# A change to a kernel

A Trainium2 kernel in raw Bass. Each change is traced through the code before it is run; then its result is given, and at the end why.

## The inputs

From the reference program:

~~~python
kernel_name = 'mk_seq_postln_d1_jaxref_r8_1f3d50'
~~~

The reference program's inputs, by name, type and shape:

~~~text
L0_attn_x: float32 [1, 2048, 128]
L0_attn_Wq: float32 [128, 1024]
L0_attn_Wk: float32 [128, 1024]
L0_attn_Wv: float32 [128, 256]
L0_attn_Wa: float32 [128, 8]
L0_attn_Wb: float32 [128, 8]
L0_attn_Wg: float32 [128, 256]
L0_attn_Wo: float32 [256, 128]
L0_attn_A_log: float32 [8]
L0_attn_dt_bias: float32 [8]
L0_attn_conv_q: float32 [1024, 4]
L0_attn_conv_k: float32 [1024, 4]
L0_attn_conv_v: float32 [256, 4]
L0_attn_o_norm_w: float32 [32]
L0_ffn_k0: bool [256, 512]
L0_ffn_k1: bool [512, 512]
L0_ffn_k2: bool [512, 128]
L0_ffn_s0: float32 []
L0_ffn_s1: float32 []
L0_ffn_s2: float32 []
~~~

## The kernel

This version passes the check below. Parts that the changes do not touch are left out, as marked.

~~~python
from contextlib import ExitStack
import concourse.bass as bass
from concourse import mybir
F32 = mybir.dt.float32
F16 = mybir.dt.float16
U8 = mybir.dt.uint8
ALU = mybir.AluOpType
ACT = mybir.ActivationFunctionType
AX = mybir.AxisListType
P = 128
C = 64
B = 32
GT = 512
TPG = GT // P
CPG = GT // C
# ... lines 16 to 18 left out
EARLY = 36
LN_EXP = "natural_log_exp_and_others"
LN2 = 0.6931471805599453
def weave(a, b):
    at = sorted([((k + 0.5) / len(a), 0, k) for k in range(len(a))] + [((k + 0.5) / len(b), 1, k) for k in range(len(b))])
    return [(a, b)[which][k] for _, which, k in at]
def order(groups, heads):
    def project(s):
        if s >= groups:
            return []
        out = []
        for i in range(2 * heads):
            out += [("begin", s, i), ("proj", s, i)]
            if i >= 2:
                out.append(("norm2", s, i - 2))
# ... lines 34 to 77 stand in the diff
                  k0, k1, k2, s0, s1, s2, out):
    T, D = x.shape
    H = A_log.shape[0]
    VD = Wv.shape[1] // H
    HV = H * VD
    F = k1.shape[0]
    assert D == P and Wq.shape[1] == H * P and HV == 2 * P and F == 4 * P and T % GT == 0
    NT = T // P
    NG = T // GT
    NP = 2 * H + 2
    HH = H // 2
    steps = order(NG, H)
# ... lines 90 to 99 stand in the diff
            return ctx.enter_context(nc.sbuf_tensor(name, shape, dt))
        def sem(name):
            return ctx.enter_context(nc.semaphore(name))
        bank = [ctx.enter_context(nc.psum_tensor(f"bank{i}", [P, 512], F32)) for i in range(8)]
        proj_bank, ring_bank, norm_bank = bank[0:2], (bank[2], bank[3], bank[6]), bank[7]
        read_ps = bank[4][:, 0:HV]
        state_ps = bank[4][:, HV:2 * HV]
# ... lines 107 to 115 left out
        wg = sb("wg", [P, HV])
        wab = sb("wab", [P, 2 * H])
        wo = sb("wo", [P, 2, P])
# ... lines 119 to 121 left out
        s_in = sb("s_in", [P, 3])
        s_work = sb("s_work", [P, 6])
        w0 = sb("w0", [P, F], F16)
        w1 = sb("w1", [P, 4, F], F16)
        w2 = sb("w2", [P, 4, P], F16)
# ... lines 127 to 131 left out
        kq = [sb(f"kq{i}", [P, H, TPG, 4 * C]) for i in range(2)]
# ... lines 133 to 143 left out
        unit = sb("unit", [P, B, B])
# ... lines 145 to 149 left out
        gate = [sb(f"gate{i}", [P, TPG, HV]) for i in range(2)]
        keyd = sb("keyd", [P, 2, H, P])
        state = sb("state", [P, 2, HV])
# ... lines 153 to 156 left out
        sol = sb("sol", [P, HV])
        o_t = sb("o_t", [P, TPG, HV])
# ... lines 159 to 183 left out
        k0_raw = k_raw[:, 0:2 * F].rearrange("p (a f) -> p a f", a=2)
        k1_raw = k_raw[:, 2 * F:6 * F].rearrange("p (a f) -> p a f", a=4)
        k2_raw = k_raw[:, 6 * F:6 * F + 4 * P].rearrange("p (a f) -> p a f", a=4)
# ... lines 187 to 189 left out
        w0_raw = amat[:, 3, :, :].rearrange("p h t -> p (h t)").bitcast(F16).rearrange("p (a f) -> p a f", a=2)
        scratch = nc.dram_tensor("scratch", (2, 2, P, B * B), F32, kind="Internal").ap()
        ld_x = [sem(f"ld_x{q}") for q in range(4)]
        ld_taps = [sem(f"ld_taps{q}") for q in range(5)]
        ld_w, ld_small, ld_mlp = sem("ld_w"), sem("ld_small"), sem("ld_mlp")
        consts = sem("consts")
        pool_done = sem("pool_done")
        dve_done = sem("dve_done")
        act_done = sem("act_done")
        xt_ps, xt_done = sem("xt_ps"), sem("xt_done")
# ... lines 200 to 206 stand in the diff
        rows_done = sem("rows_done")
        n2_max, log_done, norms_done, cneg_done = sem("n2_max"), sem("log_done"), sem("norms_done"), sem("cneg_done")
        gate_act, gate_done = sem("gate_act"), sem("gate_done")
# ... lines 210 to 216 stand in the diff
        keyd_done = sem("keyd_done")
        read_done, gp_step, rhs_done = sem("read_done"), sem("gp_step"), sem("rhs_done")
        solve_done, sol_done, state_mm, state_done, stateg_done = (sem("solve_done"), sem("sol_done"),
                                                                   sem("state_mm"), sem("state_done"),
                                                                   sem("stateg_done"))
        outs_done, o_done = sem("outs_done"), sem("o_done")
        rms_step, rms_ln, rms_done, o_ready = sem("rms_step"), sem("rms_ln"), sem("rms_done"), sem("o_ready")
        ot_done, ln_step, ln_ln, rstd_done, xn_done = (sem("ot_done"), sem("ln_step"),
                                                                sem("ln_ln"), sem("rstd_done"), sem("xn_done"))
        xh_done, xlo_done, h_hi, h_lo = sem("xh_done"), sem("xlo_done"), sem("h_hi"), sem("h_lo")
        y_step, y_ln, y_rstd, fin_done = sem("y_step"), sem("y_ln"), sem("y_rstd"), sem("fin_done")
        xres_in = [sem(f"xres_in{i}") for i in range(2)]
        stored = [sem(f"stored{i}") for i in range(2)]
        NCONST = 12
        N_SMALL, N_W, N_MLP = 9, 3, 3
# ... lines 232 to 241 left out
        def wait_ring(eng, step):
            eng.wait_ge(ring_done, ring_use[step] + 1)
            return ring_bank[ring_use[step] % 3]
        def bank_read(step):
            name, s, i = step
            tile = TPG * s + i
            return {"logs": (n2_max, s + 1), "gate": (gate_act, TPG // 2 * s + i + 1),
# ... lines 249 to 255 stand in the diff
        def _(sp):
            for q in range(4):
                sp.dma_start(x_in[:, 4 * q:4 * q + 4, :],
                             x[4 * q * P:(4 * q + 4) * P, :].rearrange("(n p) d -> p n d", p=P)).then_inc(ld_x[q], 16)
            sp.dma_start(wab[:, 0:H], Wa).then_inc(ld_small, 16)
            sp.dma_start(wab[:, H:2 * H], Wb).then_inc(ld_small, 16)
# ... lines 262 to 267 stand in the diff
            n = HH * P * TAPS
            for half in range(2):
                for w, conv in enumerate((conv_k, conv_q)):
                    sp.dma_start(taps_qk[:, w, half * n:(half + 1) * n],
# ... lines 272 to 284 stand in the diff
                    u = (4 * j + b) * H
                    sp.dma_start(scratch[0, s % 2, u:u + H, :].rearrange("h (i t) -> i h t", t=B),
                                 nmat[b * B:(b + 1) * B, j, :, b % 2 * B:(b % 2 + 1) * B]).then_inc(unit_out, 16)
            for name, s, i in steps:
                if name == "scores" and i % 2:
                    to_units(s, i // 2)
# ... lines 291 to 326 stand in the diff
            def then_next(ins):
                n_done[0] += 1
                ins.then_inc(pool_done, 1)
                pool.wait_ge(pool_done, n_done[0])
# ... lines 331 to 354 left out
            for a in range(2):
                half = slice(C * a, C * a + C)
                for w in range(2):
                    last = nc.gpsimd.tensor_copy(tri_kq[half, a, w, :], tri[half, :])
                if a == 0:
                    then_next(last)
            last.then_inc(consts, 1)
# ... lines 362 to 378 stand in the diff
                m, w = i // 2, i % 2
                pool.wait_ge(silu_done, NP * s + i + 1)
                if i >= 2:
                    pool.wait_ge(n2_done, 2 * H * s + i - 1)
                elif s > 0:
                    pool.wait_ge(ring_done, ring_use[("vals", s - 1, 1)] + 1)
# ... lines 385 to 388 left out
                nc.gpsimd.tensor_tensor(dst, src, src, ALU.mult).then_inc(sq_done, 1)
            def gates(s, jj):
                pool.wait_ge(gate_act, TPG // 2 * s + jj + 1)
                both = gate[s % 2][:, 2 * jj:2 * jj + 2, :].rearrange("p a (h v) -> p (a h) v", v=VD)
                nc.gpsimd.tensor_tensor(both, both, onw[:, :].unsqueeze(1).to_broadcast([P, 2 * H, VD]), ALU.mult
                                        ).then_inc(gate_done, 1)
            def decay(s, j):
# ... lines 396 to 401 stand in the diff
                pool.wait_ge(cneg_done, s + 1)
                if tile >= 2:
                    pool.wait_ge(scores_done, 2 * (tile - 1))
                    pool.wait_ge(dend_done, tile - 1)
                nc.gpsimd.tensor_tensor(dec[:, tile % 2], over(tile_heads(cneg, j), C),
                                        later[:, :].unsqueeze(1).to_broadcast([P, H, C]), ALU.add
                                        ).then_inc(dmask_done, 1)
            def stateg(c):
                if c > 0:
                    pool.wait_ge(state_done, c)
                nc.gpsimd.tensor_tensor(heads(state_g[:, :]), heads(state[:, c % 2, :]),
                                        over(tile_heads(decay_end[:, c % 2], c // 2), VD), ALU.mult
                                        ).then_inc(stateg_done, 1)
# ... lines 415 to 426 stand in the diff
        def _(act):
            nc.scalar.preload_act_table_set(LN_EXP)
# ... lines 429 to 431 left out
            act.wait_ge(ld_small, 16 * N_SMALL + 16)
            nc.scalar.activation(neg_a[:, :], neg_a[:, :], ACT.Exp).then_inc(ea_done, 1)
# ... lines 434 to 437 left out
            def cum():
# ... lines 439 to 441 left out
                nc.scalar.activation(decay_end[:, :, :], bank[6][:, 0:2 * P].rearrange("p (a n) -> p a n", a=2),
                                     ACT.Exp).then_inc(dg_done, 1)
            def proj(s, i):
# ... lines 445 to 452 left out
                if s >= 2:
                    act.wait_ge(read_done, CPG * (s - 1))
# ... lines 455 to 469 left out
            def logs(s):
# ... lines 471 to 482 left out
            def decay(s, j):
# ... lines 484 to 490 left out
            def cross1(s, j):
                tile = TPG * s + j
                ps = wait_ring(act, ("cross1", s, j))
                if tile >= 1:
                    act.wait_ge(ring_done, ring_use[("cross2", (tile - 1) // TPG, (tile - 1) % TPG)] + 1)
                for a in range(2):
                    rows = slice(C * a + B, C * a + C)
                    last = nc.scalar.activation(z21[rows], ps[rows, 0:HV].rearrange("p (h t) -> p h t", t=B), ACT.Copy)
                last.then_inc(z21_done, 1)
            def cross2(s, j):
                ps = wait_ring(act, ("cross2", s, j))
                for a in range(2):
                    rows = slice(C * a, C * a + B)
                    last = nc.scalar.activation(umat[rows, j, :, B:C],
                                                ps[rows, 0:HV].rearrange("p (h t) -> p h t", t=B), ACT.Copy,
                                                scale=-1.0)
                last.then_inc(u12_done, 1)
            def solve(s, i):
                c = CPG * s + i
                rows = slice(C * (c % 2), C * (c % 2) + C)
                act.wait_ge(solve_done, c + 1)
# ... lines 512 to 518 stand in the diff
                nc.scalar.activation(orms[:, :], oss[:, :], ACT.Ln, scale=1.0 / VD, bias=eps[:, 0:1]
# ... lines 520 to 540 stand in the diff
            def up(s, j):
                tile = TPG * s + j
                ps = wait_ring(act, ("up", s, j))
                if tile >= 1:
                    act.wait_ge(ring_done, ring_use[("mid", (tile - 1) // TPG, (tile - 1) % TPG)] + 1)
                nc.scalar.activation(h1[:, 0, :], ps[:, :], ACT.Relu).then_inc(h_hi, 1)
            def mid(s, j):
                tile = TPG * s + j
                ps = wait_ring(act, ("mid", s, j))
# ... lines 550 to 556 stand in the diff
                nc.scalar.activation(rstd[:, :], mv[:, 1:2], ACT.Ln, bias=eps[:, 0:1]).then_inc(y_ln, 1)
# ... lines 558 to 564 stand in the diff
                elif name == "cum":
                    cum()
                elif name in do:
                    do[name](s, i)
        @block.vector
        def _(dve):
            n_done = [0]
            def then_next(ins):
                n_done[0] += 1
                ins.then_inc(dve_done, 1)
                dve.wait_ge(dve_done, n_done[0])
            vec = nc.vector
            dve.wait_ge(ld_small, 16 * N_SMALL + 16)
# ... lines 578 to 585 left out
            vec.tensor_scalar(s_work[:, 5:6], s_work[:, 4:5], s_in[:, 2:3], None, ALU.mult).then_inc(sgn_done, 1)
# ... lines 587 to 594 left out
            for i in range(NP):
                m, w = i // 2, i % 2
                src = wqk_raw[:, w, m * P:(m + 1) * P] if m < H else wv_raw[:, w * P:(w + 1) * P]
                dve.wait_ge(ld_taps[2 * (m // HH) + w if m < H else 4], 16)
# ... lines 599 to 620 left out
            def logs(s):
# ... lines 622 to 636 left out
            def vals(s, jj):
# ... lines 638 to 645 left out
            def decay(s, j):
                tile = TPG * s + j
                ps = wait_ring(dve, ("decay", s, j))
                dve.wait_ge(dmask_done, tile + 1)
                vec.tensor_tensor(dec[:, tile % 2], ps[:, :].rearrange("p (h t) -> p h t", t=C),
                                             dec[:, tile % 2], ALU.add).then_inc(darg_done, 1)
            def scores(s, i):
                j, hh = i // 2, i % 2
                tile = TPG * s + j
                hs = slice(HH * hh, HH * hh + HH)
                ps = wait_ring(dve, ("scores", s, i))[:, :].rearrange("p (h w t) -> p h w t", w=2, t=C)
                dve.wait_ge(dec_done, tile + 1)
                if s >= 1:
                    dve.wait_ge(unit_out, 16 * 4 * TPG * s)
                    dve.wait_ge(ring_done, ring_use[("cross1", s - 1, TPG - 1)] + 1)
                    dve.wait_ge(outs_done, CPG * s)
                vec.tensor_tensor(nmat[:, j, hs, :], ps[:, :, 0, :], dec[:, tile % 2, hs, :], ALU.mult)
                vec.tensor_tensor(amat[:, j, hs, :], ps[:, :, 1, :], dec[:, tile % 2, hs, :],
                                             ALU.mult).then_inc(scores_done, 1)
            def invert(s, t):
                base = 63 * s
                if t == 1:
                    dve.wait_ge(unit_in, 16 * (s + 1))
                    vec.memset(unit[:, :, :].rearrange("p i t -> p (i t)")[:, 0:B * B:B + 1], 1.0).then_inc(inv_step, 1)
                dve.wait_ge(inv_step, base + 2 * t - 1)
                cut = prod[:, 0:t * t].rearrange("p (r i) -> p r i", i=t)
                vec.tensor_tensor(cut, unit[:, 0:t, 0:t], unit[:, 0:t, t].unsqueeze(1).to_broadcast([P, t, t]),
                                  ALU.mult).then_inc(inv_step, 1)
                dve.wait_ge(inv_step, base + 2 * t)
# ... lines 675 to 681 stand in the diff
                    rows = slice(C * a, C * a + B)
                    last = vec.transpose(t11[rows], umat[rows, j, :, 0:B])
                last.then_inc(t11_done, 1)
            def keys(s, i):
                j, hh = i // 2, i % 2
                tile = TPG * s + j
                ps = wait_ring(dve, ("keys", s, i))
                dve.wait_ge(dend_done, tile + 1)
                if tile >= 2:
                    dve.wait_ge(state_mm, 2 * (tile - 1))
# ... lines 692 to 695 left out
            def read(s, i):
                c = CPG * s + i
                a, tile = c % 2, c // 2
                rows = slice(C * a, C * a + C)
                dve.wait_ge(read_done, c + 1)
                k_rows = slice(C * (1 - a), C * (2 - a))
                vec.tensor_tensor(heads(gpk[rows, :]), heads(read_ps[k_rows, :]),
                                  over(tile_heads(decay_kq[k_rows, a], tile), VD), ALU.mult).then_inc(gp_step, 1)
                vec.tensor_tensor(heads(gpq[rows, :]), heads(read_ps[rows, :]),
                                  over(tile_heads(decay_kq[rows, a], tile), VD), ALU.mult).then_inc(gp_step, 1)
                dve.wait_ge(gp_step, 2 * c + 1)
                dve.wait_ge(nv_done, TPG // 2 * (s + 1))
                if c >= 2:
                    dve.wait_ge(solve_done, c - 1)
                vec.tensor_tensor(rhs[rows, :], nv[rows, tile % TPG, :], gpk[rows, :], ALU.subtract
                                  ).then_inc(rhs_done, 1)
            def new_state(s, i):
                c = CPG * s + i
                dve.wait_ge(state_mm, c + 1)
                dve.wait_ge(stateg_done, c + 1)
                vec.tensor_tensor(state[:, (c + 1) % 2, :], state_ps, state_g[:, :], ALU.add).then_inc(state_done, 1)
            def outs(s, i):
                c = CPG * s + i
                tile = c // 2
                rows = slice(C * (c % 2), C * (c % 2) + C)
                dve.wait_ge(outs_done, c + 1)
# ... lines 722 to 728 stand in the diff
                tile = TPG * s + j
                o = o_t[:, tile % TPG, :]
                dve.wait_ge(o_done, 2 * tile + 2)
                dve.wait_ge(norms_done, s + 1)
                vec.tensor_tensor(heads(o), heads(o), over(tile_heads(inv_q[s % 2], j), VD), ALU.mult
                                  ).then_inc(rms_step, 1)
                dve.wait_ge(rms_step, 3 * tile + 1)
                vec.tensor_tensor(osq[:, :], o, o, ALU.mult).then_inc(rms_step, 1)
                dve.wait_ge(rms_step, 3 * tile + 2)
# ... lines 738 to 743 stand in the diff
                vec.tensor_tensor(heads(o), heads(o), over(orms[:, :], VD), ALU.mult).then_inc(o_ready, 1)
            def layer_stats(src, step_sem, base):
                vec.bn_stats(stats[:, :], src).then_inc(step_sem, 1)
                dve.wait_ge(step_sem, base + 2)
# ... lines 748 to 766 stand in the diff
            def hidden(name, s, j, buf):
                ps = wait_ring(dve, (name, s, j))
                dve.wait_ge(h_hi, 2 * (TPG * s + j) + (2 if name == "mid" else 1))
                vec.scalar_tensor_tensor(out=buf[:, 1, :], in0=ps[:, :], scalar=0.0, in1=buf[:, 0, :],
                                                    op0=ALU.max, op1=ALU.subtract).then_inc(h_lo, 1)
            def down(s, j):
                tile = TPG * s + j
                ps = wait_ring(dve, ("down", s, j))
                vec.scalar_tensor_tensor(out=x3[:, :], in0=ps[:, 0:P], scalar=s_work[:, 5:6],
                                                    in1=xn[:, tile % 2, :], op0=ALU.mult, op1=ALU.add
# ... lines 777 to 782 stand in the diff
                    dve.wait_ge(stored[tile % 2], 16 * (tile // 2))
# ... lines 784 to 790 stand in the diff
                    logs(s)
                elif name == "cum":
                    cum()
                elif name in ("up", "mid"):
                    hidden(name, s, i, h1 if name == "up" else h2)
                elif name in do:
                    do[name](s, i)
        @block.tensor
        def _(pe):
            mm = nc.tensor.matmul
# ... lines 801 to 806 left out
            pe.wait_ge(ld_small, 16 * N_SMALL + 16)
# ... lines 808 to 813 left out
            def cum():
                pe.wait_ge(consts, 2)
                pe.wait_ge(g_done, 1)
# ... lines 817 to 823 left out
            def take_ring(step):
                n = ring_use[step]
                if n >= 3:
                    pe.wait_ge(*bank_read(ring_steps[n - 3]))
                elif n == 2:
                    pe.wait_ge(dg_done, 1)
                return ring_bank[n % 3]
# ... lines 831 to 851 left out
            def logs(s, _):
# ... lines 853 to 864 left out
            def vals(s, jj):
# ... lines 866 to 872 left out
            def decay(s, j):
# ... lines 874 to 877 left out
            def scores(s, i):
                j, hh = i // 2, i % 2
# ... lines 880 to 888 left out
                last.then_inc(ring_done, 1)
            def cross1(s, j):
# ... lines 891 to 897 left out
                last.then_inc(ring_done, 1)
            def cross2(s, j):
                ps = take_ring(("cross2", s, j))
                pe.wait_ge(z21_done, TPG * s + j + 1)
                for a in range(2):
                    src, dst = slice(C * a + B, C * a + C), slice(C * a, C * a + B)
                    for h in range(H):
                        last = mm(ps[dst, h * B:(h + 1) * B], z21[src, h, :], umat[src, j, h, B:C],
                                  start=True, stop=True)
                last.then_inc(ring_done, 1)
            def keys(s, i):
                j, hh = i // 2, i % 2
                ps = take_ring(("keys", s, i))
                for h in range(HH):
# ... lines 912 to 925 stand in the diff
                pe.wait_ge(rhs_done, c + 1)
                pe.wait_ge(u12_done, c // 2 + 1)
                if c >= 1:
                    pe.wait_ge(o_done, c)
                for h in range(H):
# ... lines 931 to 946 stand in the diff
                for h in range(H):
# ... lines 948 to 973 stand in the diff
                        last = mm(ps[:, cols], w0[:, cols], xh[:, part, :], start=(part == 0), stop=(part == 1))
                last.then_inc(ring_done, 1)
            def mid(s, j):
                ps = take_ring(("mid", s, j))
                pe.wait_ge(h_lo, 2 * (TPG * s + j) + 1)
                for f in range(4):
                    cols = slice(f * P, (f + 1) * P)
# ... lines 981 to 984 left out
                last.then_inc(ring_done, 1)
            def down(s, j):
                ps = take_ring(("down", s, j))
                pe.wait_ge(h_lo, 2 * (TPG * s + j) + 2)
                for k in range(4):
                    for part in range(2):
                        last = mm(ps[:, 0:P], h2[:, part, k * P:(k + 1) * P], w2[:, k, :],
# ... lines 992 to 999 stand in the diff
                elif name in do:
                    do[name](s, i)
_NAMES = ("L0_attn_x L0_attn_Wq L0_attn_Wk L0_attn_Wv L0_attn_Wa L0_attn_Wb L0_attn_Wg L0_attn_Wo L0_attn_A_log "
          "L0_attn_dt_bias L0_attn_conv_q L0_attn_conv_k L0_attn_conv_v L0_attn_o_norm_w L0_ffn_k0 L0_ffn_k1 "
          "L0_ffn_k2 L0_ffn_s0 L0_ffn_s1 L0_ffn_s2").split()
def kernel(**inputs):
# ... lines 1006 to 1010 left out
    for name in _NAMES:
# ... lines 1012 to 1017 left out
        args.append(nc.dram_tensor(f"in_{name}", a.shape, mybir.dt.from_np(a.dtype), kind="ExternalInput").ap())
    T, D = arrays["in_L0_attn_x"].shape
    args.append(nc.dram_tensor("out", (T, D), F32, kind="ExternalOutput").ap())
# ... lines 1021 to 1023 left out
~~~

## The check

Each version is built for the chip and then run in the instruction-level simulator with its race detector on. The run must end, and the outputs must be finite and agree with the reference within bounds. A version can fail by a data race, a semaphore race, a deadlock, NaN or inf, wrong values, a read of memory that it has not written, or a refusal by the build. The simulator fills memory that was never written with NaN and refuses most reads of bytes that still belong to an earlier tile.

## Change 1, to the kernel above

~~~diff
--- before.py
+++ after.py
@@ -34,44 +34,41 @@
         out += [("norm2", s, i) for i in (2 * heads - 2, 2 * heads - 1)]
         out += [(name, s, i) for i in (2 * heads, 2 * heads + 1) for name in ("begin", "proj")]
         return out + [("gate", s, jj) for jj in range(TPG // 2)]
-    def solve_for(s):
-        first = [("logs", s, 0)] + [("vals", s, jj) for jj in range(TPG // 2)]
-        for j in range(TPG):
-            first.append(("decay", s, j))
-            for hh in range(2):
-                first.append(("scores", s, 2 * j + hh))
-        first.append(("units", s, 0))
-        second = [("invert", s, t) for t in range(1, B)] + [("blocks", s, 0)]
-        third = []
-        for j in range(TPG):
-            third += [("turn", s, j), ("cross1", s, j), ("cross2", s, j)]
-        return first, second, third
-    def recur(s, cs):
-        out = []
-        for c in cs:
-            if c % 2 == 0:
-                out += [("keys", s, c), ("keys", s, c + 1)]
-            out += [("read", s, c), ("solve", s, c), ("state", s, c), ("outs", s, c)]
-        return out
-    def finish(s, j):
-        return [(name, s, j) for name in ("rms", "mix", "ln1", "up", "mid", "down")]
     def prepare(s):
         if s >= groups:
             return []
-        first, second, third = solve_for(s)
-        ahead = project(s + 1)[:EARLY]
+        first = [("logs", s, 0)] + [("vals", s, jj) for jj in range(TPG // 2)]
+        blocks = []
+        for j in range(TPG):
+            blocks.append(("decay", s, j))
+            for hh in range(2):
+                blocks.append(("scores", s, 2 * j + hh))
+        blocks.append(("units", s, 0))
         if s > 0:
-            first = first[:3] + weave(first[3:], finish(s - 1, TPG - 1))
-        return first + (weave(second, ahead) if ahead else second) + third
+            blocks = weave(blocks, finish(s - 1, TPG - 1))
+        invert = [("invert", s, t) for t in range(1, B)] + [("blocks", s, 0)]
+        return first + blocks + weave(invert, project(s + 1)[:EARLY])
+    def recur(s, j):
+        c = 2 * j
+        out = [("keys", s, c), ("keys", s, c + 1), ("read_half", s, c), ("read", s, c)]
+        if j == 0:
+            out += [("turn", s, 0), ("cross1", s, 0), ("cross2", s, 0)]
+        out += [("solve", s, c), ("state_half", s, c), ("state", s, c), ("outs", s, c)]
+        if j + 1 < TPG:
+            out += [("turn", s, j + 1), ("cross1", s, j + 1)]
+        out += [("read_half", s, c + 1), ("read", s, c + 1)]
+        if j + 1 < TPG:
+            out.append(("cross2", s, j + 1))
+        return out + [("solve", s, c + 1), ("state_half", s, c + 1), ("state", s, c + 1), ("outs", s, c + 1)]
+    def finish(s, j):
+        return [(name, s, j) for name in ("rms", "gated", "turn_o", "mix", "ln1", "split", "up", "mid", "down", "ln2")]
     steps = project(0) + [("cum", 0, 0)] + prepare(0)
     for s in range(groups):
         ahead = project(s + 1)[EARLY:]
         n = -(-len(ahead) // TPG)
         for j in range(TPG):
-            part = ahead[j * n:(j + 1) * n] + (finish(s, j - 1) if j else [])
-            if j and len(ahead):
-                part = weave(ahead[j * n:(j + 1) * n], finish(s, j - 1))
-            steps += weave(recur(s, (2 * j, 2 * j + 1)), part) if part else recur(s, (2 * j, 2 * j + 1))
+            part = weave(ahead[j * n:(j + 1) * n], finish(s, j - 1) if j else [])
+            steps += weave(recur(s, j), part)
         steps += prepare(s + 1)
     return steps + finish(groups - 1, TPG - 1)
 def post_ln_block(nc, x, Wq, Wk, Wv, Wa, Wb, Wg, Wo, A_log, dt_bias, conv_q, conv_k, conv_v, o_norm_w,
@@ -90,10 +87,8 @@
     ring_use = {}
     for st in steps:
         name, s, i = st
-        if name in ("logs", "gate", "vals", "decay", "scores", "cross1", "cross2", "keys", "mix", "ln1", "up", "mid", "down"):
+        if name in ("logs", "gate", "vals", "decay", "scores", "cross1", "cross2", "keys", "turn_o", "mix", "split", "up", "mid", "down"):
             ring_use[st] = len(ring_use)
-            if name == "mix":
-                ring_use[("mix2", s, i)] = len(ring_use)
     ring_steps = list(ring_use)
     with ExitStack() as ctx:
         def sb(name, shape, dt=F32):
@@ -200,7 +195,7 @@
         z_ps, cum_ps = sem("z_ps"), sem("cum_ps")
         mag_done, lnp_done, g_done, lnb_done, dg_done = (sem("mag_done"), sem("lnp_done"), sem("g_done"),
                                                          sem("lnb_done"), sem("dg_done"))
-        ea_done, mlpw_done, sgn_done = sem("ea_done"), sem("mlpw_done"), sem("sgn_done")
+        ea_done, mlpw_step, mlpw_done, sgn_done = sem("ea_done"), sem("mlpw_step"), sem("mlpw_done"), sem("sgn_done")
         proj_done, wtap_done = sem("proj_done"), sem("wtap_done")
         silu_done, sq_done, n2_done = sem("silu_done"), sem("sq_done"), sem("n2_done")
         ring_done = sem("ring_done")
@@ -210,7 +205,9 @@
         gtri_done, dmask_done, darg_done, dec_done, dend_done = (sem("gtri_done"), sem("dmask_done"),
                                                                  sem("darg_done"), sem("dec_done"), sem("dend_done"))
         scores_done = sem("scores_done")
-        unit_out, unit_in, block_out, block_in = sem("unit_out"), sem("unit_in"), sem("block_out"), sem("block_in")
+        unit_out, unit_in = sem("unit_out"), sem("unit_in")
+        block_out = [sem(f"block_out{j}") for j in range(TPG)]
+        block_in = [sem(f"block_in{j}") for j in range(TPG)]
         inv_step = sem("inv_step")
         t11_done, z21_done, u12_done, nv_done = sem("t11_done"), sem("z21_done"), sem("u12_done"), sem("nv_done")
         zero_done = sem("zero_done")
@@ -249,7 +246,7 @@
                     "vals": (nv_done, TPG // 2 * s + i + 1), "decay": (darg_done, tile + 1),
                     "scores": (scores_done, 2 * TPG * s + i + 1), "keys": (keyd_done, 2 * TPG * s + i + 1),
                     "cross1": (z21_done, tile + 1), "cross2": (u12_done, tile + 1),
-                    "mix": (ot_done, tile + 1), "mix2": (ln_step, 3 * tile + 1), "ln1": (xlo_done, tile + 1),
+                    "turn_o": (ot_done, tile + 1), "mix": (ln_step, 3 * tile + 1), "split": (xlo_done, tile + 1),
                     "up": (h_lo, 2 * tile + 1), "mid": (h_lo, 2 * tile + 2), "down": (y_step, 3 * tile + 1)}[name]
         block = ctx.enter_context(nc.Block())
         @block.sync
@@ -262,6 +259,10 @@
             sp.dma_start(bias_ab[:, 0:H], dt_bias.partition_broadcast(P)).then_inc(ld_small, 16)
             sp.dma_start(neg_a[:, :], A_log.partition_broadcast(P)).then_inc(ld_small, 16)
             sp.dma_start(onw[:, :], o_norm_w.partition_broadcast(P)).then_inc(ld_small, 16)
+            sp.dma_start(wg[:, :], Wg).then_inc(ld_small, 16)
+            sp.dma_start(wo[:, :, :], Wo.rearrange("(a p) n -> p a n", p=P)).then_inc(ld_small, 16)
+            for n, s_n in enumerate((s0, s1, s2)):
+                sp.dma_start(s_in[:, n:n + 1], s_n.partition_broadcast(P)).then_inc(ld_small, 16)
             sp.dma_start(wqk_raw[:, 0, :], Wk).then_inc(ld_w, 16)
             sp.dma_start(wqk_raw[:, 1, :], Wq).then_inc(ld_w, 16)
             sp.dma_start(wv_raw, Wv).then_inc(ld_w, 16)
@@ -272,13 +273,9 @@
                                  conv.rearrange("c j -> (c j)")[half * n:(half + 1) * n].partition_broadcast(P)
                                  ).then_inc(ld_taps[2 * half + w], 16)
             sp.dma_start(taps_v, conv_v.rearrange("c j -> (c j)").partition_broadcast(P)).then_inc(ld_taps[4], 16)
-            sp.dma_start(wg[:, :], Wg).then_inc(ld_small, 16)
-            for n, s_n in enumerate((s0, s1, s2)):
-                sp.dma_start(s_in[:, n:n + 1], s_n.partition_broadcast(P)).then_inc(ld_small, 16)
             sp.dma_start(k0_raw, k0.rearrange("(a p) f -> p a f", p=P)).then_inc(ld_mlp, 16)
             sp.dma_start(k1_raw, k1.rearrange("(a p) f -> p a f", p=P)).then_inc(ld_mlp, 16)
             sp.dma_start(k2_raw, k2.rearrange("(a p) f -> p a f", p=P)).then_inc(ld_mlp, 16)
-            sp.dma_start(wo[:, :, :], Wo.rearrange("(a p) n -> p a n", p=P)).then_inc(ld_small, 16)
             def to_units(s, j):
                 sp.wait_ge(scores_done, 2 * (TPG * s + j) + 2)
                 for b in range(4):
@@ -291,36 +288,41 @@
                 elif name == "units":
                     sp.wait_ge(unit_out, 16 * 4 * TPG * (s + 1))
                     if s == 0:
-                        sp.wait_ge(mlpw_done, 1)
+                        sp.wait_ge(mlpw_done, 2)
                     else:
-                        sp.wait_ge(block_out, 16 * s)
+                        for j in range(TPG):
+                            sp.wait_ge(block_out[j], 16 * s)
                     sp.dma_start(unit[:, :, :].rearrange("p i t -> p (i t)"), scratch[0, s % 2]).then_inc(unit_in, 16)
                 elif name == "blocks":
                     sp.wait_ge(inv_step, 63 * (s + 1))
-                    sp.dma_start(scratch[1, s % 2], unit[:, :, :].rearrange("p i t -> p (i t)")).then_inc(block_out, 16)
-                    sp.wait_ge(block_out, 16 * (s + 1))
+                    for j in range(TPG):
+                        us = slice(4 * H * j, 4 * H * (j + 1))
+                        sp.dma_start(scratch[1, s % 2, us], unit[us, :, :].rearrange("p i t -> p (i t)")
+                                     ).then_inc(block_out[j], 16)
                     if s >= 1:
                         sp.wait_ge(solve_done, CPG * s)
                     sp.wait_ge(zero_done, 1)
                     for j in range(TPG):
+                        sp.wait_ge(block_out[j], 16 * (s + 1))
                         for b in range(4):
                             u = (4 * j + b) * H
                             sp.dma_start(umat[b * B:(b + 1) * B, j, :, b % 2 * B:(b % 2 + 1) * B],
                                          scratch[1, s % 2, u:u + H, :].rearrange("h (i t) -> i h t", t=B)
-                                         ).then_inc(block_in, 16)
+                                         ).then_inc(block_in[j], 16)
                 elif name == "rms":
                     tile = TPG * s + i
                     if tile >= 2:
                         sp.wait_ge(ln_step, 3 * (tile - 2) + 1)
                     sp.dma_start(xres[:, tile % 2, :], x[tile * P:(tile + 1) * P, :]).then_inc(xres_in[tile % 2], 16)
-                elif name == "down":
+                elif name == "ln2":
                     tile = TPG * s + i
                     sp.wait_ge(fin_done, tile + 1)
                     sp.dma_start(out[tile * P:(tile + 1) * P, :], fin[:, tile % 2, :]).then_inc(stored[tile % 2], 16)
             for i in range(2):
                 sp.wait_ge(stored[i], 16 * NT // 2)
             sp.wait_ge(unit_out, 16 * 4 * TPG * NG)
-            sp.wait_ge(block_out, 16 * NG)
+            for j in range(TPG):
+                sp.wait_ge(block_out[j], 16 * NG)
         @block.gpsimd
         def _(pool):
             n_done = [0]
@@ -362,17 +364,28 @@
             pool.wait_ge(consts, 2)
             pool.wait_ge(wtap_done, NP)
             nc.gpsimd.memset(umat[:, :, :, :], 0.0).then_inc(zero_done, 1)
-            def mlp_weights():
-                pool.wait_ge(ld_mlp, 16 * N_MLP)
-                pool.wait_ge(sgn_done, 1)
-                pool.wait_ge(dg_done, 1)
-                then_next(nc.gpsimd.tensor_scalar(w0_raw, k0_raw, 2.0, None, ALU.mult))
-                then_next(nc.gpsimd.tensor_tensor(w0[:, :], w0_raw[:, 0, :], w0_raw[:, 1, :], ALU.subtract))
-                nc.gpsimd.tensor_scalar(w2[:, :, :], k2_raw, 2.0, -1.0, ALU.mult, ALU.add)
-                then_next(nc.gpsimd.tensor_scalar(w1[:, :, :], k1_raw, 2.0, -1.0, ALU.mult, ALU.add))
-                nc.gpsimd.tensor_scalar(w0[:, :], w0[:, :], s_work[:, 1:2], None, ALU.mult)
-                nc.gpsimd.tensor_scalar(w1[:, :, :], w1[:, :, :], s_work[:, 3:4], None, ALU.mult
-                                        ).then_inc(mlpw_done, 1)
+            def mlp_weights(part):
+                if part == 0:
+                    pool.wait_ge(ld_mlp, 16 * N_MLP)
+                    pool.wait_ge(sgn_done, 1)
+                    nc.gpsimd.tensor_scalar(w0_raw, k0_raw, 2.0, None, ALU.mult).then_inc(mlpw_step, 1)
+                elif part == 1:
+                    pool.wait_ge(mlpw_step, 1)
+                    nc.gpsimd.tensor_tensor(w0[:, :], w0_raw[:, 0, :], w0_raw[:, 1, :], ALU.subtract
+                                            ).then_inc(mlpw_step, 1)
+                elif part == 2:
+                    pool.wait_ge(mlpw_step, 2)
+                    nc.gpsimd.tensor_scalar(w0[:, :], w0[:, :], s_work[:, 1:2], None, ALU.mult)
+                    nc.gpsimd.tensor_scalar(w2[:, :, :], k2_raw, 2.0, -1.0, ALU.mult, ALU.add)
+                elif part < 5:
+                    ks = slice(2 * (part - 3), 2 * (part - 2))
+                    nc.gpsimd.tensor_scalar(w1[:, ks, :], k1_raw[:, ks, :], 2.0, -1.0, ALU.mult, ALU.add
+                                            ).then_inc(mlpw_step, 1)
+                elif part < 7:
+                    ks = slice(2 * (part - 5), 2 * (part - 4))
+                    pool.wait_ge(mlpw_step, part - 2)
+                    nc.gpsimd.tensor_scalar(w1[:, ks, :], w1[:, ks, :], s_work[:, 3:4], None, ALU.mult
+                                            ).then_inc(mlpw_done, 1)
             def squares(s, i):
                 if i >= 2 * H:
                     return
@@ -396,6 +409,7 @@
                 tile = TPG * s + j
                 if tile >= 1:
                     pool.wait_ge(darg_done, tile)
+                pool.wait_ge(g_done, 1)
                 nc.gpsimd.tensor_tensor(g_tri[:, :, :], over(tile_heads(g, tile), C),
                                         tri[:, :].unsqueeze(1).to_broadcast([P, H, C]), ALU.mult
                                         ).then_inc(gtri_done, 1)
@@ -415,12 +429,12 @@
             for name, s, i in steps:
                 if name == "proj":
                     squares(s, i)
+                    if s == 0 and i % 2 and i >= 3:
+                        mlp_weights((i - 3) // 2)
                 elif name == "gate":
                     gates(s, i)
                 elif name == "decay":
                     decay(s, i)
-                elif name == "logs" and s == 0:
-                    mlp_weights()
                 elif name == "read":
                     stateg(CPG * s + i)
         @block.scalar
@@ -512,7 +526,7 @@
                 if c >= 2:
                     act.wait_ge(outs_done, c - 1)
                 nc.scalar.activation(sol[rows, :], solve_ps[rows, :], ACT.Copy).then_inc(sol_done, 1)
-            def rms(s, j):
+            def gated(s, j):
                 tile = TPG * s + j
                 nc.scalar.preload_act_table_set(LN_EXP)
                 act.wait_ge(rms_step, 3 * tile + 3)
@@ -520,21 +534,23 @@
                                      ).then_inc(rms_ln, 1)
                 act.wait_ge(rms_ln, tile + 1)
                 nc.scalar.activation(orms[:, :], orms[:, :], ACT.Exp, scale=-0.5).then_inc(rms_done, 1)
-            def mix(s, j):
-                tile = TPG * s + j
-                ps = wait_ring(act, ("mix", s, j))
+            def turn_o(s, j):
+                tile = TPG * s + j
+                ps = wait_ring(act, ("turn_o", s, j))
                 if tile >= 1:
-                    act.wait_ge(ring_done, ring_use[("mix2", (tile - 1) // TPG, (tile - 1) % TPG)] + 1)
+                    act.wait_ge(ring_done, ring_use[("mix", (tile - 1) // TPG, (tile - 1) % TPG)] + 1)
                 nc.scalar.activation(oT[:, :, :], ps[:, 0:HV].rearrange("p (a t) -> p a t", a=2), ACT.Copy
-                                                ).then_inc(ot_done, 1)
+                                     ).then_inc(ot_done, 1)
+            def ln1(s, j):
+                tile = TPG * s + j
                 nc.scalar.preload_act_table_set(LN_EXP)
                 act.wait_ge(ln_step, 3 * tile + 3)
                 nc.scalar.activation(rstd[:, :], mv[:, 1:2], ACT.Ln, bias=eps[:, 0:1]).then_inc(ln_ln, 1)
                 act.wait_ge(ln_ln, tile + 1)
                 nc.scalar.activation(rstd[:, :], rstd[:, :], ACT.Exp, scale=-0.5).then_inc(rstd_done, 1)
-            def ln1(s, j):
-                tile = TPG * s + j
-                ps = wait_ring(act, ("ln1", s, j))
+            def split(s, j):
+                tile = TPG * s + j
+                ps = wait_ring(act, ("split", s, j))
                 if tile >= 1:
                     act.wait_ge(ring_done, ring_use[("up", (tile - 1) // TPG, (tile - 1) % TPG)] + 1)
                 nc.scalar.activation(xh[:, 0, :], ps[:, 0:P], ACT.Copy).then_inc(xh_done, 1)
@@ -550,7 +566,7 @@
                 if tile >= 1:
                     act.wait_ge(ring_done, ring_use[("down", (tile - 1) // TPG, (tile - 1) % TPG)] + 1)
                 nc.scalar.activation(h2[:, 0, :], ps[:, :], ACT.Relu).then_inc(h_hi, 1)
-            def down(s, j):
+            def ln2(s, j):
                 tile = TPG * s + j
                 nc.scalar.preload_act_table_set(LN_EXP)
                 act.wait_ge(y_step, 3 * tile + 3)
@@ -558,7 +574,8 @@
                 act.wait_ge(y_ln, tile + 1)
                 nc.scalar.activation(rstd[:, :], rstd[:, :], ACT.Exp, scale=-0.5).then_inc(y_rstd, 1)
             do = {"proj": proj, "gate": gates, "decay": decay, "cross1": cross1, "cross2": cross2,
-                  "solve": solve, "rms": rms, "mix": mix, "ln1": ln1, "up": up, "mid": mid, "down": down}
+                  "solve": solve, "gated": gated, "turn_o": turn_o, "ln1": ln1, "split": split, "up": up, "mid": mid,
+                  "ln2": ln2}
             for name, s, i in steps:
                 if name == "logs":
                     logs(s)
@@ -675,7 +692,7 @@
                 vec.tensor_reduce(unit[:, 0:t, t], cut, AX.X, ALU.add, negate=True).then_inc(inv_step, 1)
             def turn(s, j):
                 tile = TPG * s + j
-                dve.wait_ge(block_in, 16 * 4 * TPG * (s + 1))
+                dve.wait_ge(block_in[j], 16 * 4 * (s + 1))
                 if tile >= 1:
                     dve.wait_ge(z21_done, tile)
                 for a in range(2):
@@ -722,7 +739,7 @@
                 dve.wait_ge(gp_step, 2 * c + 2)
                 if s >= 1:
                     dve.wait_ge(o_ready, tile - TPG + 1)
-                    dve.wait_ge(ring_done, ring_use[("mix", s - 1, i // 2)] + 1)
+                    dve.wait_ge(ring_done, ring_use[("turn_o", s - 1, i // 2)] + 1)
                 vec.tensor_tensor(o_t[rows, tile % TPG, :], outs_ps[rows, :], gpq[rows, :], ALU.add
                                   ).then_inc(o_done, 1)
             def rms(s, j):
@@ -738,6 +755,9 @@
                 if tile >= 1:
                     dve.wait_ge(rms_done, tile)
                 vec.tensor_reduce(oss[:, :], heads(osq[:, :]), AX.X, ALU.add).then_inc(rms_step, 1)
+            def gated(s, j):
+                tile = TPG * s + j
+                o = o_t[:, tile % TPG, :]
                 dve.wait_ge(gate_done, TPG // 2 * (s + 1))
                 then_next(vec.tensor_tensor(o, o, gate[s % 2][:, j, :], ALU.mult))
                 dve.wait_ge(rms_done, tile + 1)
@@ -748,19 +768,21 @@
                 vec.bn_aggr(mv[:, :], stats[:, :]).then_inc(step_sem, 1)
             def mix(s, j):
                 tile = TPG * s + j
-                ps = wait_ring(dve, ("mix2", s, j))
+                ps = wait_ring(dve, ("mix", s, j))
                 dve.wait_ge(xres_in[tile % 2], 16 * (tile // 2 + 1))
                 vec.tensor_tensor(x1[:, :], ps[:, 0:P], xres[:, tile % 2, :], ALU.add
                                              ).then_inc(ln_step, 1)
                 dve.wait_ge(ln_step, 3 * tile + 1)
                 layer_stats(x1[:, :], ln_step, 3 * tile)
+            def ln1(s, j):
+                tile = TPG * s + j
                 dve.wait_ge(ln_step, 3 * tile + 3)
                 dve.wait_ge(rstd_done, tile + 1)
                 vec.tensor_scalar(xn[:, j % 2, :], x1[:, :], mv[:, 0:1], rstd[:, 0:1], ALU.subtract, ALU.mult
                                   ).then_inc(xn_done, 1)
-            def ln1(s, j):
-                tile = TPG * s + j
-                ps = wait_ring(dve, ("ln1", s, j))
+            def split(s, j):
+                tile = TPG * s + j
+                ps = wait_ring(dve, ("split", s, j))
                 dve.wait_ge(xh_done, tile + 1)
                 vec.tensor_tensor(xh[:, 1, :], ps[:, 0:P], xh[:, 0, :], ALU.subtract
                                              ).then_inc(xlo_done, 1)
@@ -777,6 +799,8 @@
                                                     ).then_inc(y_step, 1)
                 dve.wait_ge(y_step, 3 * tile + 1)
                 layer_stats(x3[:, :], y_step, 3 * tile)
+            def ln2(s, j):
+                tile = TPG * s + j
                 dve.wait_ge(y_step, 3 * tile + 3)
                 dve.wait_ge(y_rstd, tile + 1)
                 if tile >= 2:
@@ -784,7 +808,8 @@
                 vec.tensor_scalar(fin[:, tile % 2, :], x3[:, :], mv[:, 0:1], rstd[:, 0:1], ALU.subtract, ALU.mult
                                   ).then_inc(fin_done, 1)
             do = {"decay": decay, "scores": scores, "invert": invert, "turn": turn, "keys": keys,
-                  "read": read, "state": new_state, "outs": outs, "rms": rms, "mix": mix, "ln1": ln1, "down": down,
+                  "read": read, "state": new_state, "outs": outs, "rms": rms, "gated": gated, "mix": mix, "ln1": ln1,
+                  "split": split, "down": down, "ln2": ln2,
                   "vals": vals}
             for name, s, i in steps:
                 if name == "logs":
@@ -912,14 +937,19 @@
                     last = nc.tensor.transpose(ps[:, h * P:(h + 1) * P],
                                                kq[s % 2][:, HH * hh + h, j, C:3 * C], ident[:, :])
                 last.then_inc(ring_done, 1)
-            def read(s, i):
+            def read_heads(s, i, hs):
+                c = CPG * s + i
+                for h in hs:
+                    last = mm(read_ps[:, h * VD:(h + 1) * VD], kq[s % 2][:, h, i // 2, i % 2 * P:(i % 2 + 1) * P],
+                              state[:, c % 2, h * VD:(h + 1) * VD], start=True, stop=True)
+                return last
+            def read_half(s, i):
                 c = CPG * s + i
                 if c > 0:
                     pe.wait_ge(state_done, c)
-                for h in range(H):
-                    last = mm(read_ps[:, h * VD:(h + 1) * VD], kq[s % 2][:, h, i // 2, i % 2 * P:(i % 2 + 1) * P],
-                              state[:, c % 2, h * VD:(h + 1) * VD], start=True, stop=True)
-                last.then_inc(read_done, 1)
+                read_heads(s, i, range(HH))
+            def read(s, i):
+                read_heads(s, i, range(HH, H)).then_inc(read_done, 1)
             def solve(s, i):
                 c = CPG * s + i
                 rows = slice(C * (c % 2), C * (c % 2) + C)
@@ -931,16 +961,21 @@
                     last = mm(solve_ps[rows, h * VD:(h + 1) * VD], umat[rows, i // 2, h, :],
                               rhs[rows, h * VD:(h + 1) * VD], start=True, stop=True)
                 last.then_inc(solve_done, 1)
-            def new_state(s, i):
+            def state_heads(s, i, hs):
                 c = CPG * s + i
                 rows = slice(C * (c % 2), C * (c % 2) + C)
+                for h in hs:
+                    last = mm(state_ps[:, h * VD:(h + 1) * VD], keyd[rows, c // 2 % 2, h, :],
+                              sol[rows, h * VD:(h + 1) * VD], start=True, stop=True)
+                return last
+            def state_half(s, i):
+                c = CPG * s + i
                 pe.wait_ge(sol_done, c + 1)
                 pe.wait_ge(gp_step, 2 * c + 2)
                 pe.wait_ge(keyd_done, 2 * (c // 2) + 2)
-                for h in range(H):
-                    last = mm(state_ps[:, h * VD:(h + 1) * VD], keyd[rows, c // 2 % 2, h, :],
-                              sol[rows, h * VD:(h + 1) * VD], start=True, stop=True)
-                last.then_inc(state_mm, 1)
+                state_heads(s, i, range(HH))
+            def new_state(s, i):
+                state_heads(s, i, range(HH, H)).then_inc(state_mm, 1)
             def outs(s, i):
                 c = CPG * s + i
                 rows = slice(C * (c % 2), C * (c % 2) + C)
@@ -948,26 +983,28 @@
                     last = mm(outs_ps[rows, h * VD:(h + 1) * VD], amat[rows, i // 2, h, :],
                               sol[rows, h * VD:(h + 1) * VD], start=True, stop=True)
                 last.then_inc(outs_done, 1)
-            def mix(s, j):
-                tile = TPG * s + j
-                ps = take_ring(("mix", s, j))
+            def turn_o(s, j):
+                tile = TPG * s + j
+                ps = take_ring(("turn_o", s, j))
                 pe.wait_ge(o_ready, tile + 1)
                 for w in range(2):
                     last = nc.tensor.transpose(ps[:, w * P:(w + 1) * P], o_t[:, tile % TPG, w * P:(w + 1) * P], ident[:, :])
                 last.then_inc(ring_done, 1)
-                ps = take_ring(("mix2", s, j))
+            def mix(s, j):
+                tile = TPG * s + j
+                ps = take_ring(("mix", s, j))
                 pe.wait_ge(ot_done, tile + 1)
                 for w in range(2):
                     last = mm(ps[:, 0:P], oT[:, w, :], wo[:, w, :], start=(w == 0), stop=(w == 1))
                 last.then_inc(ring_done, 1)
-            def ln1(s, j):
-                ps = take_ring(("ln1", s, j))
+            def split(s, j):
+                ps = take_ring(("split", s, j))
                 pe.wait_ge(xn_done, TPG * s + j + 1)
                 nc.tensor.transpose(ps[:, 0:P], xn[:, j % 2, :], ident[:, :]).then_inc(ring_done, 1)
             def up(s, j):
                 ps = take_ring(("up", s, j))
                 pe.wait_ge(xlo_done, TPG * s + j + 1)
-                pe.wait_ge(mlpw_done, 1)
+                pe.wait_ge(mlpw_done, 2)
                 for f in range(4):
                     cols = slice(f * P, (f + 1) * P)
                     for part in range(2):
@@ -992,8 +1029,8 @@
                                   start=(k == 0 and part == 0), stop=(k == 3 and part == 1))
                 last.then_inc(ring_done, 1)
             do = {"begin": begin, "proj": proj, "norm2": norm2, "logs": logs, "gate": gates, "vals": vals, "decay": decay, "scores": scores,
-                  "cross1": cross1, "cross2": cross2, "keys": keys, "read": read, "solve": solve,
-                  "state": new_state, "outs": outs, "mix": mix, "ln1": ln1, "up": up, "mid": mid, "down": down}
+                  "cross1": cross1, "cross2": cross2, "keys": keys, "read_half": read_half, "read": read, "solve": solve,
+                  "state_half": state_half, "state": new_state, "outs": outs, "turn_o": turn_o, "mix": mix, "split": split, "up": up, "mid": mid, "down": down}
             for name, s, i in steps:
                 if name == "cum":
                     cum()
~~~

### Trace

1. Hunks, in the diff's order:
- `order`: `prepare`, `recur` and `finish` rewritten. `turn`, `cross1` and `cross2` move into `recur`; `read_half`, `state_half`, `gated`, `turn_o`, `split` and `ln2` are new names.
- `ring_use`: `mix`/`mix2`/`ln1` become `turn_o`/`mix`/`split`.
- Semaphores: `mlpw_step` is added; `block_out` and `block_in` become lists of four.
- `bank_read` is renamed to match.
- SP: `wg`, `wo` and `s_in` load earlier; `unit` is stored in four parts.
- Pool: `mlp_weights` is cut into parts run during `project(0)`; `dg_done` wait removed; `g_done` wait added to `decay`.
- ACT, DVE, PE: bodies split along the new names.

2. Sizes. `z21` is filled from `ps[rows, 0:HV]` with t=B, so H*32=256 and H=8, VD=32, HH=4, NP=18. `x_in` and `ld_x` have four quarters of four tiles, giving NT=16 and NG=4. `project(s)` has 32+14+2+4+2 = 54 entries. After EARLY=36, 18 remain, n=5, and the parts are 5, 5, 5, 3. For the last group, n=0 and `weave(x, [])` divides by no empty length. The four slices cover everything.

3. Ring. Does each ring step get exactly one `ring_done` increment, in list order? PE `turn_o`, `mix` and `split` each end in one increment, and `ln1` and `ln2` are absent from both the ring list and PE's `do`. The readers match: `turn_o` → `ot_done` tile+1, `mix` → `ln_step` 3*tile+1, `split` → `xlo_done` tile+1. The two gates of `project(0)` take n=0 and 1, then `cum` uses bank 6, then `logs` takes n=2 and waits `dg_done`. The count holds.

4. Can a wait point at a later step, which would hang the in-order queues? For c=0, PE runs keys 0, keys 1, read_half, read, cross1, cross2, solve, state_half, state, outs. DVE runs keys, read, turn, state, outs. `solve` waits `rhs_done` 1 and `u12_done` 1, both from earlier entries. For c=1: cross1 of tile 1, read_half, read, cross2 of tile 1, solve. `solve` waits `o_done` 1, from outs 0. At tile 3 there is no following turn. `turn` waits `z21_done` tile, from the preceding cross1. All point backwards.

5. Bank 4 holds `read_ps` and `state_ps`. Can a half-write meet a DVE read? `read_half(c)` waits `state_done, c`, so DVE has finished `state_ps` of c-1. DVE `read` waits `read_done` c+1, incremented only after the second half. `state_half` waits `gp_step, 2 * c + 2`, so both DVE reads of `read_ps` are finished, and `new_state` waits `state_mm` c+1. Each head is one start/stop matmul on disjoint columns, so interleaved clears of written bits lose no partial sum. The Trainium skill says matmuls complete in program order, so the last increment covers both halves.

6. `umat` and DRAM. Part j stores units 32j to 32j+31, since `4 * H * j` is 32j; loads for tile j use u=(4j+b)*8, the same range, after `block_out[j]` 16*(s+1). DVE waits `block_in[j]` 64*(s+1): four DMAs of 16 per group. The next group's loads are issued after `solve_done, CPG * s`, which follows the wait through turn, cross1 and solve, so no increments mix. `solve` of tile j reads only `umat[rows, j]`. The next `unit` load waits for all four stores. Scratch for s=2 is overwritten after SP at s=1 saw `solve_done` 8, so the s=0 loads have finished.

7. MLP parts: i=3,5,...,17 give parts 0 to 7, and part 7 matches no branch. `mlpw_step` reaches 1, 2, then 3 and 4 in parts 3 and 4. Part 5 waits 3 for `w1[:, 0:2]`, part 6 waits 4 for `w1[:, 2:4]`. `mlpw_done` ends at 2, which SP and `up` both wait for. The `w0` and `w2` writes without an increment stand earlier on the Pool queue; each core does its share in order and the later instruction completes only when all cores have, so `mlpw_done` covers them.

8. Does dropping `dg_done` expose `w0_raw`, which lies in `amat[:, 3]`, now written during `project(0)`? Pool has already waited `wtap_done, NP`, and squares 3 has waited `silu_done` 4, so raw weights and taps are consumed. The first printed `amat` writer is DVE `scores`, behind `dec_done`, whose chain contains Pool's `dmask_done`, later on the Pool queue. The left-out alias lines show no other user of `amat[:, 3]`.

9. What else leaned on that wait? `decay` reads `g`; the new `g_done` wait covers it. `stateg(0)` reads `decay_end`, written by ACT before `dg_done`. PE waits `dg_done` at n=2, and Pool's `decay` for tile 1 waits `darg_done` 1, which follows a later ring step. So `stateg` is ordered. `s_work` is covered by `sgn_done` in part 0.

10. `ld_small`: wab 2, bias, neg_a, onw, wg, wo and s_in 3 make ten, 160, equal to 16*9+16. The moved loads stay in the same total.

11. The finish chain. `gated` reads `o` after `rms` has waited `rms_step` 3*tile+1, and its first write follows the wait for 3*tile+2, which ends the `osq` read. ACT's `orms` write waits the next tile's `rms_step`, after DVE's earlier `gated` on the same queue. `rstd` is rewritten in `ln2` after `y_step` 3*tile+3, past DVE `ln1`; `mv` is rewritten in `down`, also past DVE `ln1`. ACT and DVE reads of the `split` bank are separated by `xh_done`. `outs` for tile t waits `o_ready` t-3 and `turn_o` of the earlier group, both listed before it. SP's `ln2` needs only the same entry or earlier entries. The Ln passes in `gated`, `ln1` and `ln2` each follow a table preload in the same step.

12. No fault is met. The riskiest new access is the early Pool write of `w0_raw`, closed by `wtap_done, NP` before it and `dmask_done` after; hidden aliases leave the remaining doubt. The forecast is a pass.

Verdict before the run: it passes the check (chance of passing: 83 in 100).

### Result

The version passed the check.

## Why change 1 passed

A near version failed with a data race:

~~~text
RaceCondition: Single-core race (core 0)
READ(g) without proper synchronization with prior op WRITE(g) which is DVE instruction #30, but this READ is only synchronized with DVE instructions through #28.
Prior Instruction I-1813 : DVE TensorScalarPtr wait:S[ea_done]>=1 out=[dt.float32@g_set:[[128, 128], [1, 128]]] in=[dt.float32@g_set:[[128, 128], [1, 128]], -1, dt.float32@neg_a_set:[[8, 128], [0, 16], [1, 8]]] op0=AluOpType.mult reverse0=False op1=AluOpType.mult reverse1=False apply_transpose=False is_tensor_scalar_addr=False is_scalar_tensor_tensor=True is_tensor_tensor_scan=False negate_second_output=False  update:S[dve_done]++1
[cut]
~~~

From that version to this one:

~~~diff
--- before.py
+++ after.py
@@ -410,4 +410,5 @@
                 if tile >= 1:
                     pool.wait_ge(darg_done, tile)
+                pool.wait_ge(g_done, 1)
                 nc.gpsimd.tensor_tensor(g_tri[:, :, :], over(tile_heads(g, tile), C),
                                         tri[:, :].unsqueeze(1).to_broadcast([P, H, C]), ALU.mult
~~~

The place most easily broken is Pool's first `decay` at tile 0, where `over(tile_heads(g, tile), C)` reads `g`, which DVE writes. In the kernel before the change, `mlp_weights` ran at `logs` for `s == 0` and held `pool.wait_ge(dg_done, 1)`. ACT raises `dg_done` in `cum` from bank 6, and PE's `cum` opens with `pe.wait_ge(consts, 2)` and `pe.wait_ge(g_done, 1)`, so that wait also ordered Pool after `g`. The change runs `mlp_weights` during `project(0)` and drops the wait.

Nothing before the read replaces it: `darg_done` is waited for only when `tile >= 1`, and `cneg_done` only after the read. The added `pool.wait_ge(g_done, 1)` supplies the order directly.

The near version differs by that line alone. Its message says the read of `g` is synchronised only through DVE #28 while the write is #30. The printed part does not name the reader; it is likely the `g_tri` multiply.

The rule comes from the code and the message: a read on another engine needs a wait that covers the last write. The increment of `g_done` is left out, but this pass shows that waiting for it is enough for the simulator. A chip run is not run.

The trace in hindsight. The forecast was right. Step 9 decided it: it asked what else leaned on the dropped `dg_done` wait and closed `g` with the new `g_done` line. 

Step 12 named the early `w0_raw` write as the riskiest access, while the near version broke at `g`. Step 8 rested on left-out alias lines and on the left-out ACT `decay` for `dec_done`; the pass settles that doubt for the simulator. Step 9 relied on the left-out increment of `g_done`, and the two runs together settle that the wait covers the write.

To carry over. When a block is moved to an earlier place on an engine's queue and loses a wait, list every later read on that engine which the wait ordered indirectly, beginning with the first trip, where guarded waits such as `if tile >= 1` are skipped.
